# A change to a kernel

A Trainium2 kernel in raw Bass for eight cores. Each change is traced through the code before it is run; then its result is given, and at the end why.

## The inputs

From the reference program:

~~~python
kernel_name = 'mk_seq_postln_d1_jaxref_1024_5d4c30'
~~~

The reference program's inputs, by name, type and shape, before any split over the cores:

~~~text
L0_attn_hidden_states: float32 [16, 2048, 1024]
L0_attn_ln1_g: float32 [1024]
L0_attn_ln1_b: float32 [1024]
L0_attn_wq: float32 [1024, 1024]
L0_attn_bq: float32 [1024]
L0_attn_wk: float32 [1024, 1024]
L0_attn_bk: float32 [1024]
L0_attn_wv: float32 [1024, 1024]
L0_attn_bv: float32 [1024]
L0_attn_wproj: float32 [1024, 1024]
L0_attn_bproj: float32 [1024]
L0_attn_ln2_g: float32 [1024]
L0_attn_ln2_b: float32 [1024]
L0_attn_w1: float32 [1024, 4096]
L0_attn_b1: float32 [4096]
L0_attn_w2: float32 [4096, 1024]
L0_attn_b2: float32 [1024]
L0_ffn_router_w: float32 [8, 1024]
L0_ffn_Wg: float32 [8, 2816, 1024]
L0_ffn_Wu: float32 [8, 2816, 1024]
L0_ffn_Wd: float32 [8, 1024, 2816]
~~~

## The kernel

This version passes the check below. Parts that the changes do not touch are left out, as marked.

~~~python
import numpy as np
import ml_dtypes
from contextlib import ExitStack
import concourse.bass as bass
import concourse.mybir as mybir
from concourse.bass_utils import run_bass_kernel_spmd
from concourse.bass import IndirectOffsetOnAxis
from concourse.alu_op_type import AluOpType as ALU
F32 = mybir.dt.float32
BF16 = mybir.dt.bfloat16
I32 = mybir.dt.int32
U32 = mybir.dt.uint32
AF = mybir.ActivationFunctionType
AX = mybir.AxisListType
HID = 1024
HD = 64
EPS = 1e-5
E_EXP = 8
I_MOE = 2816
I_FFN = 4096
KB = 1024
TB = 128
SKIP = float(1 << 22)
NW1, NW2 = 11, 4
NWC = NW1 + NW2
def windows_for(S):
    return [(max(0, i - 128), min(S, i + 384)) for i in range(0, S, 256)]
def alpha_table(S):
    wins = windows_for(S)
    nw = len(wins)
    al = np.arange(256, dtype=np.float64) / 255.0
    row = np.zeros(512 * nw, dtype=np.float64)
    for w, (start, end) in enumerate(wins):
        L = end - start
        ov = 0 if w == 0 else 256
        for c in range(L):
            if c < ov:
                val = al[c]
            elif w < nw - 1 and c >= L - 256:
                val = 1.0 - al[c - (L - 256)]
# ... lines 41 to 47 stand in the diff
    NT = S // 128
    NFB = NSEQ * S // 512
    wins = windows_for(S)
    NW = len(wins)
    NTOK = NSEQ * S
    NTA = NTOK // 128
    NBLK = 2 * NTOK // TB + E_EXP - 1
    INFO_ROWS = E_EXP * NTOK + NBLK * TB
    NKB = NTOK // TB
    scale = float(HD) ** (-0.5)
    def din(name, shape, dt):
        return nc.dram_tensor(name, shape, dt, kind="ExternalInput").ap()
    x = din("x", [NSEQ, S, HID], F32)
    y = nc.dram_tensor("y", [NSEQ, S, HID], F32, kind="ExternalOutput").ap()
    wq = din("wq", [HID, HID], F32)
    wk = din("wk", [HID, HID], F32)
    wv = din("wv", [HID, HID], F32)
    wproj = din("wproj", [HID, HID], F32)
    w1 = din("w1", [HID, I_FFN], F32)
    w2 = din("w2", [I_FFN, HID], F32)
    router_t = din("router_t", [HID, E_EXP], F32)
    w_up = din("w_up", [E_EXP * NW1 * 128, 4096], F32)
# ... lines 70 to 78 stand in the diff
    d_b2 = din("c_b2", [128, HID], F32)
    d_bq = din("c_bq", [128, 8], F32)
    d_bk = din("c_bk", [128, 8], F32)
    d_b1 = din("c_b1", [128, 32], F32)
    d_tri = din("c_tri", [128, 128], BF16)
    d_iota = din("c_iota", [128, 320], F32)
# ... lines 85 to 96 left out
    ctx = ExitStack()
    with ctx:
        base = (nc.sbuf_base + 31) // 32 * 32
        def place(name, shape, dtype, offset):
            return nc.alloc_sbuf_tensor_at(name, list(shape), dtype, offset=base + offset)
        def sem(name):
            return ctx.enter_context(nc.semaphore(name))
        PB = 200 * KB
        ident = place("ident", [128, 128], BF16, PB)
        ones = place("ones", [128, 128], BF16, PB + 256)
        c_bq = place("c_bq", [128, 8], F32, PB + 512)
        c_bk = place("c_bk", [128, 8], F32, PB + 544)
        c_b1 = place("c_b1", [128, 32], F32, PB + 576)
        c_rt = place("c_rt", [128, 64], BF16, PB + 704)
        spot = {"at": PB + 960}
        def small(name, width, dtype):
# ... lines 113 to 119 stand in the diff
        lg4 = small("lg4", 32, F32)
        top8 = small("top8", 32, F32)
# ... lines 122 to 144 left out
        half_neg = small("half_neg", 4, F32)
# ... lines 146 to 150 left out
        kbk = small("kbk", 72, F32)
        same = small("same", 72, F32)
# ... lines 153 to 187 stand in the diff
        xn2T = place("xn2T", [128, 8 * 512], BF16, 160 * KB)
        xn2 = [place(f"xn2{b}", [128, HID], BF16, 168 * KB + b * 2 * KB) for b in range(2)]
# ... lines 190 to 201 left out
        outb = [place(f"outb{b}", [128, HID], F32, 164 * KB + b * 4 * KB) for b in range(2)]
        widx = place("widx", [128, NBLK * NWC], I32, 172 * KB)
# ... lines 204 to 244 stand in the diff
        s_pmm = sem("proj_mm")
        s_pev = sem("proj_out")
# ... lines 247 to 280 left out
        s_xg = [sem(f"x_in{b}") for b in range(2)]
# ... lines 282 to 296 left out
        def stage_end(eng, who):
            n = stages["n"].get(who, 0) + 1
# ... lines 299 to 462 stand in the diff
        NCU, NCD = E_EXP * NW1 * 2, E_EXP * NW2 * 11 // 4
# ... lines 464 to 565 stand in the diff
            for tt in range(NT):
                b, n = tt % 2, s * NT + tt
                sp.wait_ge(s_pev, 2 * n + 2)
                sp.dma_start(out=base_hbm[128 * n:128 * n + 128, :], in_=base_t[b][:]).then_inc(s_pst[b], 16)
                sp.dma_start(out=o_hbm[128 * n:128 * n + 128, :], in_=o_bf[b][:]).then_inc(s_pst[b], 16)
            for b in range(2):
                sp.wait_ge(s_pst[b], 32 * (s + 1) * NT // 2)
        def act_proj(a, s):
            for tt in range(NT):
                if tt >= 2:
                    a.wait_ge(s_pev, s * 2 * NT + 2 * (tt - 1))
                a.dma_start(out=x0t2[tt % 2][:], in_=x[s, 128 * tt:128 * tt + 128, :]).then_inc(s_xu[tt % 2], 16)
        def dve_proj(v, s):
            v.wait_ge(s_pc, 32 * (s + 1))
            v.tensor_add(c_pb2[:], c_bproj[:], c_b2c[:])
            for tt in range(NT):
                b = tt % 2
                v.wait_ge(s_xu[b], 16 * (s * NT // 2 + tt // 2 + 1))
# ... lines 584 to 586 left out
                for ob in range(2):
                    g = 2 * tt + ob
                    pk = (g + 1) % 2
                    lo, hi = 512 * ob, 512 * ob + 512
                    v.wait_ge(s_pmm, s * 2 * NT + g + 1)
                    if ob == 0 and s * NT + tt >= 2:
                        v.wait_ge(s_pst[b], 32 * (s * NT // 2 + tt // 2))
                    v.drain()
                    v.tensor_tensor(base_t[b][:, lo:hi], psb[pk][:], x0t2[b][:, lo:hi], ALU.add)
                    v.tensor_tensor(o_bf[b][:, lo:hi], psb[pk][:], xbA[b][:, lo:hi], ALU.add).then_inc(s_pev, 1)
        def pe_proj(t, s):
            t.wait_ge(s_wp, 16 * (s + 1))
            for g in range(2 * NT):
                tt, ob, pk = g // 2, g % 2, (g + 1) % 2
                if g >= 2:
                    t.wait_ge(s_pev, s * 2 * NT + g - 1)
# ... lines 603 to 607 left out
        def sp_ffn(sp):
            def o_rows(k):
                for ti in range(4):
                    n = 4 * k + ti
                    if k:
                        sp.wait_ge(s_xn, n - 3)
                    sp.dma_start(out=o_in[ti][:], in_=o_hbm[128 * n:128 * n + 128, :]).then_inc(s_oin[ti], 16)
            def base_rows(n):
                if n >= 3:
                    sp.wait_ge(s_rst[n % 3], 16 * (n // 3))
                    sp.wait_ge(s_x1b, n - 2)
# ... lines 619 to 872 left out
        def pool_ffn(g, bc_info):
# ... lines 874 to 880 left out
            def rstd2(k):
                g.wait_ge(s_var2, k + 1)
                g.tensor_tensor(rs2[:], var2[:], half_neg[:], ALU.pow).then_inc(s_rs2, 1)
            rstd2(0)
            for k in range(NFB):
# ... lines 886 to 889 left out
                for ti in range(4):
# ... lines 891 to 896 stand in the diff
        def dve_tables(v):
            def grid(t, b, e):
                return t[:, 0:b * e].rearrange("p (b e) -> p b e", b=b)
            blocks = c_iota[:, 48:48 + NBLK]
# ... lines 901 to 935 left out
            wv = grid(widf, NBLK, NWC)
# ... lines 937 to 948 left out
        def pool_moe(g, bc_info, bc_wu, bc_wd, bc_tok):
# ... lines 950 to 953 left out
            def down_in(b, c):
                at = NWC * b + NW1 + c
# ... lines 956 to 969 left out
            def sums_out(b):
                g.wait_ge(s_var, b + 1)
                g.tensor_tensor(rst[b % 2][:], var_e[b % 2][:], half_neg[:, 0:1], ALU.pow).then_inc(s_rstd, 1)
                g.indirect_dma_start(r_hbm, IndirectOffsetOnAxis(info_g[b % 4][:, 1:2], 0), rg[b % 2][:], None,
                                     bounds_check=bc_tok, oob_is_err=False).then_inc(s_rsc, 16)
            def rows_out(b):
                g.wait_ge(s_ob, b + 1)
# ... lines 977 to 983 stand in the diff
            rows_in(0)
# ... lines 985 to 1099 left out
        def dve_moe(v):
# ... lines 1101 to 1106 left out
            for b in range(NBLK):
# ... lines 1108 to 1128 left out
                v.tensor_scalar(var_e[b % 2][:], mv[b % 2][:, 1:2], EPS, None, ALU.add).then_inc(s_var, 1)
# ... lines 1130 to 1172 left out
        def pool_program(g):
# ... lines 1174 to 1177 left out
            for s in range(NSEQ):
                pool_qkv(g, s)
# ... lines 1180 to 1186 stand in the diff
            pool_moe(g, bc_info, bc_wu, bc_wd, bc_tok)
        @block.sync
        def sp_program(sp):
            for s in range(NSEQ):
                sp_qkv(sp, s)
                stage_end(sp, "sp")
                sp_att(sp, s)
                stage_end(sp, "sp")
                sp_proj(sp, s)
                stage_end(sp, "sp")
# ... lines 1197 to 1202 stand in the diff
    t[:, 0:32] = 128 * np.arange(32)[None, :] + p[:, None]
# ... lines 1204 to 1224 left out
def _prep_inputs(kw, shard_x, w_up, w_dn):
    bf = ml_dtypes.bfloat16
    rep = lambda a: np.ascontiguousarray(
        np.broadcast_to(np.asarray(a, np.float32), (128, a.shape[-1])))
    S = shard_x.shape[1]
    m = {
# ... lines 1231 to 1236 left out
        "w2": np.ascontiguousarray(kw["L0_attn_w2"], np.float32),
        "router_t": np.ascontiguousarray(kw["L0_ffn_router_w"].T, np.float32),
        "w_up": w_up,
        "w_dn": w_dn,
# ... lines 1241 to 1248 stand in the diff
        "c_bproj": rep(kw["L0_attn_bproj"]),
        "c_b2": rep(kw["L0_attn_b2"]),
        "c_bq": np.ascontiguousarray(
            np.asarray(kw["L0_attn_bq"], np.float32).reshape(8, 128).T),
# ... lines 1253 to 1260 left out
def kernel(**kw):
    x_full = np.asarray(kw["L0_attn_hidden_states"], np.float32)
    B, S, _ = x_full.shape
# ... lines 1264 to 1270 left out
~~~

## The check

Each version is built for the chip and then run in the instruction-level simulator with its race detector on. The run must end, and the outputs must be finite and agree with the reference within bounds. A version can fail by a data race, a semaphore race, a deadlock, NaN or inf, wrong values, a read of memory that it has not written, or a refusal by the build. The simulator fills memory that was never written with NaN and refuses most reads of bytes that still belong to an earlier tile.

## Change 1, to the kernel above

~~~diff
--- before.py
+++ after.py
@@ -41,7 +41,8 @@
             else:
                 val = 1.0
             row[512 * w + c] = val
-    out = np.broadcast_to(row.astype(np.float32), (128, 512 * nw))
+    row = np.concatenate([row[0:1024], row[512 * (nw - 1):]])
+    out = np.broadcast_to(row.astype(np.float32), (128, 1536))
     return np.ascontiguousarray(out.astype(ml_dtypes.bfloat16))
 def build_program(S=2048, NSEQ=2):
     nc = bass.Bass("TRN2", target_bir_lowering=False)
@@ -70,9 +71,9 @@
     w_dn = din("w_dn", [E_EXP * NW2 * 128, 5632], F32)
     d_ident = din("c_ident", [128, 128], BF16)
     d_ones = din("c_ones", [128, 128], BF16)
-    d_alpha = din("c_alpha", [128, 512 * NW], BF16)
-    d_ln1g = din("c_ln1g", [128, HID], F32)
-    d_ln1b = din("c_ln1b", [128, HID], F32)
+    d_alpha = din("c_alpha", [128, 1536], BF16)
+    d_sel = din("c_sel", [128, 32 * 128], BF16)
+    d_ln1 = din("c_ln1", [128, 16], F32)
     d_ln2 = din("c_ln2", [128, 16], F32)
     d_bv = din("c_bv", [128, HID], F32)
     d_bproj = din("c_bproj", [128, HID], F32)
@@ -113,7 +114,13 @@
             at = spot["at"]
             spot["at"] = at + (width * (2 if dtype is BF16 else 4) + 31) // 32 * 32
             return place(name, [128, width], dtype, at)
-        statb = small("statb", 80, F32)
+        c_ln1 = small("c_ln1", 16, F32)
+        mx = small("mx", 48, F32)
+        nm = [small(f"nm{b}", 128, BF16) for b in range(2)]
+        bst1 = small("bst1", 12, F32)
+        mv1 = [small(f"mv1{b}", 2, F32) for b in range(2)]
+        var1 = [small(f"var1{b}", 1, F32) for b in range(2)]
+        rs1 = [small(f"rs1{b}", 1, F32) for b in range(2)]
         c_tri = small("c_tri", 128, BF16)
         c_iota = small("c_iota", 320, F32)
         c_ln2 = small("c_ln2", 16, F32)
@@ -153,35 +160,32 @@
         wbs = small("wbs", 72, F32)
         wbd = small("wbd", 72, F32)
         vidx = small("vidx", 72, I32)
-        W0, W1, W3, W4, W5 = 0, 32 * KB, 96 * KB, 128 * KB, 160 * KB
-        xnT = place("xnT", [128, 8 * S], BF16, W0)
+        W1 = 32 * KB
+        xnT = place("xnT", [128, 8 * S], BF16, 0)
+        ctxT = place("ctx", [128, 8 * S], BF16, 0)
         qT = place("qT", [128, 8 * S], BF16, W1)
         kT = place("kT", [128, 8 * S], BF16, W1 + 32 * KB)
-        v_tm = place("v_tm", [128, NT * 1024], BF16, W3)
-        skipt = place("skipt", [128, INFO_ROWS * 4 // 128], I32, W4)
-        x0t = [place(f"x0t{b}", [128, HID], F32, W5 + b * 4 * KB) for b in range(4)]
-        xn_tmp = [place(f"xnt{b}", [128, HID], BF16, W5 + 16 * KB + b * 2 * KB) for b in range(2)]
-        sq_scr = place("sq", [128, HID], F32, W5 + 20 * KB)
-        c_ln1g = place("ln1g", [128, HID], F32, W5 + 24 * KB)
-        c_ln1b = place("ln1b", [128, HID], F32, W5 + 28 * KB)
-        c_bv = place("bv", [128, HID], F32, W5 + 32 * KB)
-        wbuf = [place(f"wbuf{b}", [128, 8 * 1024], BF16, W4 + b * 16 * KB) for b in range(2)]
-        ctxT = place("ctx", [128, 8 * S], BF16, W0)
-        expE = place("expE", [128, 2048], BF16, W4)
-        expO = place("expO", [128, 2048], BF16, W4 + 4 * KB)
-        wrow = place("wrow", [128, 512], BF16, W4 + 8 * KB)
-        wb_sb = place("wbsb", [128, 512], F32, W4 + 9 * KB)
-        tmp256 = place("tmp256", [128, 256], BF16, W4 + 11 * KB)
-        c_alpha = place("alpha", [128, 512 * NW], BF16, W4 + 12 * KB)
-        lnr = place("lnr", [128, 512], F32, W4 + 20 * KB)
+        v_aug = place("v_aug", [128, NT * 1536], BF16, 96 * KB)
+        wbuf = [place(f"wbuf{b}", [128, 8 * 1024], BF16, 144 * KB + b * 16 * KB) for b in range(2)]
+        skipt = place("skipt", [128, INFO_ROWS * 4 // 128], I32, 144 * KB)
+        x0t = [place(f"x0t{b}", [128, HID], F32, 176 * KB + b * 4 * KB) for b in range(3)]
+        xn1 = [place(f"xn1{b}", [128, HID], BF16, 188 * KB + b * 2 * KB) for b in range(2)]
+        c_bv = place("bv", [128, HID], F32, 192 * KB)
+        mT = place("mT", [128, S], BF16, 196 * KB)
+        ex = [[place(f"ex{b}{kt}", [128, 1024], BF16, (144 + 8 * b + 2 * kt) * KB) for kt in range(4)]
+              for b in range(2)]
+        c_sel = place("sel_row", [128, 32 * 128], BF16, 160 * KB)
+        c_alpha = place("alpha", [128, 1536], BF16, 168 * KB)
+        tmp256 = [place(f"tmp{b}", [128, 256], BF16, 171 * KB + b * 512) for b in range(2)]
+        rec = [place(f"rec{b}", [128, 512], F32, 172 * KB + b * 2 * KB) for b in range(2)]
+        wbufP = place("wbufP", [128, 8 * 1024], BF16, 176 * KB)
         base_t = [place(f"base{b}", [128, HID], F32, W1 + b * 4 * KB) for b in range(2)]
         o_bf = [place(f"obf{b}", [128, HID], BF16, W1 + 8 * KB + b * 2 * KB) for b in range(2)]
-        wbufP = place("wbufP", [128, 8 * 1024], BF16, W4)
-        x0t2 = [place(f"x0u{b}", [128, HID], F32, W5 + b * 4 * KB) for b in range(2)]
-        c_bproj = place("bproj", [128, HID], F32, W5 + 8 * KB)
-        c_b2c = place("b2c", [128, HID], F32, W5 + 12 * KB)
-        c_pb2 = place("pb2", [128, HID], F32, W5 + 16 * KB)
-        xbA = [place(f"xbA{b}", [128, HID], F32, W5 + 20 * KB + b * 4 * KB) for b in range(2)]
+        x0t2 = [place(f"x0u{b}", [128, HID], F32, W1 + 12 * KB + b * 4 * KB) for b in range(2)]
+        c_bproj = place("bproj", [128, HID], F32, W1 + 20 * KB)
+        c_b2c = place("b2c", [128, HID], F32, W1 + 24 * KB)
+        c_pb2 = place("pb2", [128, HID], F32, W1 + 28 * KB)
+        xbA = [place(f"xbA{b}", [128, HID], F32, W1 + 32 * KB + b * 4 * KB) for b in range(2)]
         w1s = place("w1s", [128, 8 * I_FFN], BF16, 0)
         w2s = place("w2s", [128, 32 * HID], BF16, 64 * KB)
         h1T = place("h1T", [128, 32 * 512], BF16, 128 * KB)
@@ -204,41 +208,40 @@
         widf = place("widf", [128, NBLK * NWC], F32, 177 * KB)
         cmp = place("cmp", [128, 640], F32, 182 * KB)
         cmpb = place("cmpb", [128, 640], F32, 185 * KB)
-        psb = [ctx.enter_context(nc.psum_tensor(f"pb{i}", [128, 512], F32)) for i in range(7)]
-        pbT = ctx.enter_context(nc.psum_tensor("pbT", [128, 1024], BF16))
-        pbX = [psb[6][:].bitcast(BF16), pbT[:]]
-        pbTv = pbT[:].rearrange("p (j t) -> p j t", j=8)
+        pp = [ctx.enter_context(nc.psum_tensor(f"pp{i}", [128, 1024], F32)) for i in range(4)]
+        psb = [pp[i // 2][:, 512 * (i % 2):512 * (i % 2) + 512] for i in range(8)]
+        pbT = psb[7].bitcast(BF16)
+        pbX = [psb[6].bitcast(BF16), pbT]
+        pbL = psb[3].bitcast(BF16)
+        mb = [pp[2 + b][:, 768:832].bitcast(BF16) for b in range(2)]
         s_stage = sem("stage_end")
         s_const = sem("const_in")
         s_zero = sem("skip_set")
         s_zst = sem("skip_stored")
         s_cv = [sem(f"converted{i}") for i in range(4)]
         s_rt = sem("router_w_in")
-        s_lnc = sem("ln_const_in")
-        s_lnsum = sem("ln_sum")
-        s_lnsq = sem("ln_sq")
-        s_lnm = sem("ln_mean")
-        s_lnmm = sem("ln_mean_sq")
-        s_lnv = sem("ln_var")
-        s_lnr = sem("ln_rstd")
-        s_x0 = [sem(f"x0_in{b}") for b in range(4)]
-        s_x0u = sem("x0_normed")
-        s_tmp = sem("tm_ready")
-        s_tr = sem("transposed")
-        s_trc = sem("transpose_out")
+        s_bv = sem("bv_in")
+        s_x0 = [sem(f"x0_in{b}") for b in range(3)]
+        s_var1 = sem("ln1_var")
+        s_rs1 = sem("ln1_rstd")
+        s_xn1 = sem("ln1_normed")
+        s_t0 = sem("ln1_transposed")
+        s_e0 = sem("ln1_transpose_out")
         s_w = [sem(f"w_in{b}") for b in range(2)]
         s_qkmm = sem("qkv_mm")
         s_qkev = sem("qk_out")
         s_vev = sem("v_out")
-        s_alpha = sem("alpha_in")
+        s_mxm = sem("row_scores_mm")
+        s_mxr = sem("row_max")
+        s_nm = sem("row_max_tile")
+        s_mtr = sem("row_max_transposed")
+        s_mte = sem("row_max_out")
+        s_ac = sem("att_const_in")
         s_sc = sem("score_mm")
         s_ex = sem("exp_out")
-        s_den = sem("den_mm")
-        s_ln = sem("den_ln")
-        s_wr = sem("wrow_exp")
-        s_wa = sem("wrow_alpha")
-        s_wb = sem("wb_mm")
-        s_ctx = sem("ctx_out")
+        s_av = sem("value_mm")
+        s_wr = sem("den_inverse")
+        s_ctx = sem("ctx_read")
         s_wp = sem("wproj_in")
         s_pc = sem("proj_const_in")
         s_xu = [sem(f"xu_in{b}") for b in range(2)]
@@ -299,164 +302,241 @@
             stages["n"][who] = n
             eng.drain().then_inc(s_stage, 1)
             eng.wait_ge(s_stage, 5 * n)
-        lns = {"pe": 0, "act": 0, "dve": 0}
-        def dve_ln_sum(v, k, col, ap):
-            v.tensor_reduce(statb[:, col:col + 1], ap, AX.X, ALU.add)
-        def act_ln_sq(a, col, ap, scr):
-            a.activation(scr[:], ap, AF.Square, accum_out=statb[:, 16 + col:17 + col]).then_inc(s_lnsq, 1)
-        def dve_ln_finish(v, n, k, sq_total):
-            v.drain()
-            v.tensor_scalar_mul(statb[:, 32:32 + n], statb[:, 0:n], 1.0 / HID).then_inc(s_lnm, 1)
-            v.wait_ge(s_lnsq, sq_total)
-            v.tensor_scalar(statb[:, 48:48 + n], statb[:, 16:16 + n], 1.0 / HID, EPS, ALU.mult, ALU.add)
-            v.wait_ge(s_lnmm, k)
-            v.drain()
-            v.tensor_sub(statb[:, 48:48 + n], statb[:, 48:48 + n], statb[:, 64:64 + n]).then_inc(s_lnv, 1)
-            v.wait_ge(s_lnr, k)
-        def act_ln_finish(a, n, k):
-            a.wait_ge(s_lnm, k)
-            a.activation(statb[:, 64:64 + n], statb[:, 32:32 + n], AF.Square).then_inc(s_lnmm, 1)
-            a.wait_ge(s_lnv, k)
-            a.drain()
-            a.activation(statb[:, 64:64 + n], statb[:, 48:48 + n], AF.Ln)
-            a.drain()
-            a.activation(statb[:, 48:48 + n], statb[:, 64:64 + n], AF.Exp, scale=-0.5).then_inc(s_lnr, 1)
-        def mean(col):
-            return statb[:, 32 + col:33 + col]
-        def rstd(col):
-            return statb[:, 48 + col:49 + col]
-        LN_SEQ = 1
-        SQ_SEQ = NT
-        TR_SEQ = NT
-        def pe_transpose(t, src, n):
-            if n > 1:
-                t.wait_ge(s_trc, n - 1)
-            for j in range(8):
-                i = t.transpose(pbT[:, 128 * j:128 * j + 128], src[:, 128 * j:128 * j + 128], ident[:])
-            i.then_inc(s_tr, 1)
-        def dve_transpose_out(v, dst, cols, tt, n):
-            v.wait_ge(s_tr, n)
-            v.tensor_copy(dst[:].rearrange("p (j t) -> p j t", j=8)[:, :, cols * tt:cols * tt + cols],
-                          pbTv).then_inc(s_trc, 1)
+        def key_block(j):
+            return max(0, 256 * j - 128), min(S, 256 * j + 128)
+        NKV = S // 256 + 1
+        NF = 16 * NT
+        def x_in(n):
+            return s_x0[n % 3], 16 * (n // 3 + 1)
+        def fills(G):
+            if G < 32:
+                return (0, 0) if G < 16 else (G - 16, G - 15)
+            return min(NF, 16 + 4 * (G - 32)), min(NF, 20 + 4 * (G - 32))
         def sp_qkv(sp, s):
             if s == 0:
                 for dst, src in ((ident, d_ident), (ones, d_ones), (c_bq, d_bq), (c_bk, d_bk),
-                                 (c_b1, d_b1), (c_tri, d_tri), (c_iota, d_iota), (c_ln2, d_ln2)):
+                                 (c_b1, d_b1), (c_tri, d_tri), (c_iota, d_iota), (c_ln2, d_ln2), (c_ln1, d_ln1)):
                     sp.dma_start(out=dst[:], in_=src).then_inc(s_const, 16)
-            for dst, src in ((c_ln1g, d_ln1g), (c_ln1b, d_ln1b), (c_bv, d_bv)):
-                sp.dma_start(out=dst[:], in_=src).then_inc(s_lnc, 16)
-            for i in range(2 * NT):
-                b = i % 4
-                if i >= 4:
-                    j = i - 4
-                    if j < NT:
-                        sp.wait_ge(s_lnsum, s * NT + j + 1)
-                        sp.wait_ge(s_lnsq, s * SQ_SEQ + j + 1)
-                    else:
-                        sp.wait_ge(s_x0u, s * NT + j - NT + 1)
-                tt = i % NT
-                sp.dma_start(out=x0t[b][:], in_=x[s, 128 * tt:128 * tt + 128, :]).then_inc(s_x0[b], 16)
-        def x0_wait(eng, s, i):
-            eng.wait_ge(s_x0[i % 4], 16 * (s * NT // 2 + i // 4 + 1))
+            for tt in range(NT):
+                n = s * NT + tt
+                if n >= 3:
+                    sp.wait_ge(s_xn1, n - 2)
+                sp.dma_start(out=x0t[n % 3][:], in_=x[s, 128 * tt:128 * tt + 128, :]).then_inc(s_x0[n % 3], 16)
+                if tt == 3:
+                    sp.dma_start(out=c_bv[:], in_=d_bv).then_inc(s_bv, 16)
+            sp.wait_ge(s_qkmm, s * 96 + 64)
+            sp.dma_start(out=c_sel[:], in_=d_sel).then_inc(s_ac, 16)
+            sp.dma_start(out=c_alpha[:], in_=d_alpha).then_inc(s_ac, 16)
         def dve_qkv(v, s):
+            def stats(tt):
+                n = s * NT + tt
+                b = n % 2
+                v.wait_ge(*x_in(n))
+                for h in range(2):
+                    v.bn_stats(bst1[:, 6 * h:6 * h + 6], x0t[n % 3][:, 512 * h:512 * h + 512])
+                v.drain()
+                v.bn_aggr(mv1[b][:], bst1[:])
+                v.drain()
+                v.tensor_scalar(var1[b][:], mv1[b][:, 1:2], EPS, None, ALU.add).then_inc(s_var1, 1)
+            def norm(tt):
+                n = s * NT + tt
+                b = n % 2
+                v.wait_ge(s_rs1, n + 1)
+                if n >= 2:
+                    v.wait_ge(s_t0, n - 1)
+                v.tensor_scalar(xn1[b][:], x0t[n % 3][:], mv1[b][:, 0:1], rs1[b][:],
+                                ALU.subtract, ALU.mult).then_inc(s_xn1, 1)
+            def row_max(f):
+                t, h = f // 16, f % 16
+                j = (t + 1) // 2
+                v.wait_ge(s_mxm, s * NF + f + 1)
+                if 2 <= j <= NKV - 3:
+                    v.tensor_reduce(mx[:, 3 * h:3 * h + 3], pp[2 + f % 2][:, 0:768].rearrange("p (b k) -> p b k", b=3),
+                                    AX.X, ALU.max).then_inc(s_mxr, 1)
+                    return
+                for part in range(0 if j else 1, 3 if j < NKV - 1 else 2):
+                    lo, hi = (e - (256 * j - 384) for e in key_block(j - 1 + part))
+                    i = v.tensor_reduce(mx[:, 3 * h + part:3 * h + part + 1], pp[2 + f % 2][:, lo:hi], AX.X, ALU.max)
+                i.then_inc(s_mxr, 1)
+            def row_max_tile(t):
+                n, j = s * NT + t, (t + 1) // 2
+                parts = mx[:].rearrange("p (h b) -> p h b", b=3)
+                dst = nm[n % 2][:].rearrange("p (r a h) -> p r a h", r=2, a=4)
+                if n >= 2:
+                    v.wait_ge(s_mtr, n - 1)
+                v.drain()
+                for part in range(0 if j else 1, 2 if j < NKV - 1 else 1):
+                    i = v.tensor_tensor(dst[:, :, (j - 1 + part) % 2, :],
+                                        parts[:, :, part].unsqueeze(1).broadcast_to([128, 2, 16]),
+                                        parts[:, :, part + 1].unsqueeze(1).broadcast_to([128, 2, 16]), ALU.max)
+                i.then_inc(s_nm, 1)
+                v.drain()
+            def v_out(g):
+                tt, ob = g // 2, g % 2
+                dst = v_aug[:, 1536 * tt + 768 * ob:1536 * tt + 768 * ob + 768]
+                v.wait_ge(s_qkmm, s * 96 + 64 + g + 1)
+                v.tensor_tensor(dst.rearrange("p (h a d) -> p h a d", h=4, a=3)[:, :, 0:3:2, :],
+                                psb[(64 + g) % 3].rearrange("p (h a d) -> p h a d", h=4, a=2),
+                                c_bv[:, 512 * ob:512 * ob + 512].rearrange("p (h a d) -> p h a d", h=4, a=2),
+                                ALU.add).then_inc(s_vev, 1)
             if s == 0:
                 v.memset(half_neg[:], -0.5)
                 v.memset(skipt[:], int(SKIP)).then_inc(s_zero, 1)
-            for tt in range(NT):
-                x0_wait(v, s, tt)
-                v.tensor_reduce(statb[:, tt:tt + 1], x0t[tt % 4][:], AX.X, ALU.add).then_inc(s_lnsum, 1)
-            dve_ln_finish(v, NT, s * LN_SEQ + 1, s * SQ_SEQ + NT)
-            v.wait_ge(s_lnc, 48 * (s + 1))
-            for tt in range(NT):
-                x0_wait(v, s, NT + tt)
-                v.drain()
-                v.tensor_scalar(sq_scr[:], x0t[tt % 4][:], mean(tt), rstd(tt),
-                                ALU.subtract, ALU.mult).then_inc(s_x0u, 1)
-                v.drain()
-                v.tensor_tensor(sq_scr[:], sq_scr[:], c_ln1g[:], ALU.mult)
-                if tt >= 2:
-                    v.wait_ge(s_tr, s * TR_SEQ + tt - 1)
-                v.drain()
-                v.tensor_tensor(xn_tmp[tt % 2][:], sq_scr[:], c_ln1b[:], ALU.add).then_inc(s_tmp, 1)
-                dve_transpose_out(v, xnT, 128, tt, s * TR_SEQ + tt + 1)
-            for g in range(2 * NT):
-                tt, ob, pk = g // 2, g % 2, (64 + g + 1) % 4
-                v.wait_ge(s_qkmm, s * 96 + 64 + g + 1)
-                v.tensor_tensor(v_tm[:, 1024 * tt + 512 * ob:1024 * tt + 512 * ob + 512], psb[pk][:],
-                                c_bv[:, 512 * ob:512 * ob + 512], ALU.add).then_inc(s_vev, 1)
+                for b in range(2):
+                    v.memset(nm[b][:], 0.0)
+            stats(0)
+            for tt in range(4):
+                if tt < 3:
+                    stats(tt + 1)
+                norm(tt)
+            v.wait_ge(s_bv, 16 * (s + 1))
+            for G in range(96):
+                tb, i = G // 16, G % 16
+                if tb < 3 and i % 4 == 0:
+                    stats(4 * tb + 4 + i // 4)
+                if tb < 3 and i % 4 == 2:
+                    norm(4 * tb + 4 + i // 4)
+                if G > 64:
+                    v_out(G - 65)
+                for f in range(*fills(G)):
+                    row_max(f)
+                    if f % 16 == 15:
+                        row_max_tile(f // 16)
+            v_out(31)
         def act_qkv(a, s):
+            def ln1_out(tt):
+                n = s * NT + tt
+                a.wait_ge(s_t0, n + 1)
+                for kk in range(8):
+                    lo = S * kk + 128 * tt
+                    i = a.activation(xnT[:, lo:lo + 128], pbL[:, 128 * kk:128 * kk + 128], AF.Identity,
+                                     bias=c_ln1[:, 8 + kk:9 + kk], scale=c_ln1[:, kk:kk + 1])
+                i.then_inc(s_e0, 1)
+            def row_max_out(t):
+                n = s * NT + t
+                a.wait_ge(s_mtr, n + 1)
+                a.activation(mT[:, 128 * t:128 * t + 128], mb[t % 2], AF.Copy).then_inc(s_mte, 1)
             if s == 0:
                 a.wait_ge(s_zero, 1)
                 a.dma_start(out=info_hbm.rearrange("(p n) f -> p (n f)", p=128), in_=skipt[:]).then_inc(s_zst, 16)
-            for tt in range(NT):
-                x0_wait(a, s, tt)
-                a.drain()
-                act_ln_sq(a, tt, x0t[tt % 4][:], sq_scr)
-            act_ln_finish(a, NT, s * LN_SEQ + 1)
-            if s == 0:
-                a.wait_ge(s_const, 16 * 8)
-            for g in range(64):
-                dst, bias = (qT, c_bq) if g < 32 else (kT, c_bk)
-                j, tb, pk = (g % 32) // 4, g % 4, (g + 1) % 4
-                a.wait_ge(s_qkmm, s * 96 + g + 1)
-                a.activation(dst[:, S * j + 512 * tb:S * j + 512 * tb + 512], psb[pk][:], AF.Identity,
-                             bias=bias[:, j:j + 1]).then_inc(s_qkev, 1)
+                a.wait_ge(s_const, 16 * 9)
+            for tt in range(4):
+                ln1_out(tt)
+            for G in range(96):
+                tb, i = G // 16, G % 16
+                if G < 64:
+                    dst, bias = (qT, c_bq) if i < 8 else (kT, c_bk)
+                    j = i % 8
+                    a.wait_ge(s_qkmm, s * 96 + G + 1)
+                    a.activation(dst[:, S * j + 512 * tb:S * j + 512 * tb + 512], psb[G % 3], AF.Identity,
+                                 bias=bias[:, j:j + 1]).then_inc(s_qkev, 1)
+                if tb < 3 and i % 4 == 3:
+                    ln1_out(4 * tb + 4 + i // 4)
+                if G >= 34 and G % 4 == 2 and (G - 34) // 4 < NT - 1:
+                    row_max_out((G - 34) // 4)
+            row_max_out(NT - 1)
         def pool_qkv(g, s):
             if s == 0:
                 g.dma_start(out=c_rt[:].rearrange("p (kk e) -> p kk e", kk=8),
                             in_=router_t.rearrange("(kk p) e -> p kk e", p=128)).then_inc(s_rt, 16)
                 g.wait_ge(s_zst, 16)
-            for b, src in ((0, wq), (1, wk), (0, wv)):
-                if src is wv:
-                    g.wait_ge(s_qkmm, s * 96 + 32)
+            def w_in(b, src):
                 g.dma_start(out=wbuf[b][:].rearrange("p (kk o) -> p kk o", kk=8),
                             in_=src.rearrange("(kk p) o -> p kk o", p=128)).then_inc(s_w[b], 16)
+            w_in(0, wq)
+            w_in(1, wk)
+            c = s * (NCQ + NCA)
+            for tt in range(NT):
+                n = s * NT + tt
+                g.wait_ge(s_var1, n + 1)
+                g.tensor_tensor(rs1[n % 2][:], var1[n % 2][:], half_neg[:, 0:1], ALU.pow).then_inc(s_rs1, 1)
+                if s == 0 and tt == 3:
+                    g.memset(v_aug[:].rearrange("p (h a d) -> p h a d", a=3, d=64)[:, :, 1, :], 1.0)
+                if tt >= 4:
+                    for i in range(3):
+                        convert(g, c + 3 * (tt - 4) + i)
+            g.wait_ge(s_qkmm, s * 96 + 56)
+            w_in(0, wv)
+            for i in range(3 * (NT - 4), NCQ):
+                convert(g, c + i)
         def pe_qkv(t, s):
+            def ln1_rows(tt):
+                n = s * NT + tt
+                t.wait_ge(s_xn1, n + 1)
+                if n:
+                    t.wait_ge(s_e0, n)
+                for j in range(8):
+                    i = t.transpose(pbL[:, 128 * j:128 * j + 128], xn1[n % 2][:, 128 * j:128 * j + 128], ident[:])
+                i.then_inc(s_t0, 1)
+            def row_scores(f):
+                tt, h = f // 16, f % 16
+                j, r, c0, dst = (tt + 1) // 2, 64 * (h % 2), S * (h // 2), pp[2 + f % 2]
+                n = s * NF + f
+                if n >= 2:
+                    t.wait_ge(s_mxr, n - 1)
+                first, at = max(0, 256 * j - 384), 256 * j - 384
+                mid, last = min(S, 256 * j + 128), min(S, 256 * j + 384)
+                i = t.matmul(dst[:, first - at:mid - at], qT[r:r + 64, c0 + 128 * tt:c0 + 128 * tt + 128],
+                             kT[r:r + 64, c0 + first:c0 + mid], start=True, stop=True)
+                if j < NKV - 1:
+                    i = t.matmul(dst[:, 512:512 + last - mid], qT[r:r + 64, c0 + 128 * tt:c0 + 128 * tt + 128],
+                                 kT[r:r + 64, c0 + mid:c0 + last], start=True, stop=True)
+                i.then_inc(s_mxm, 1)
+            def row_max_rows(tt):
+                n = s * NT + tt
+                t.wait_ge(s_nm, n + 1)
+                if n >= 2:
+                    t.wait_ge(s_mte, n - 1)
+                t.transpose(mb[tt % 2], nm[n % 2][:], ident[:]).then_inc(s_mtr, 1)
             if s == 0:
-                t.wait_ge(s_const, 16 * 8)
-            for tt in range(NT):
-                t.wait_ge(s_tmp, s * NT + tt + 1)
-                pe_transpose(t, xn_tmp[tt % 2], s * TR_SEQ + tt + 1)
-            t.wait_ge(s_trc, s * TR_SEQ + NT)
-            for g in range(96):
-                pk = (g + 1) % 4
-                if g == 0:
+                t.wait_ge(s_const, 16 * 9)
+            for tt in range(4):
+                ln1_rows(tt)
+            for G in range(96):
+                tb, i, pk = G // 16, G % 16, G % 3
+                if i == 0 and tb < 4:
+                    t.wait_ge(s_e0, s * NT + 4 * tb + 4)
+                if G == 0:
                     t.wait_ge(s_w[0], 16 * (2 * s + 1))
-                if g == 32:
+                if G == 8:
                     t.wait_ge(s_w[1], 16 * (s + 1))
-                if g == 64:
+                if G == 64:
                     t.wait_ge(s_w[0], 16 * (2 * s + 2))
-                if g >= 68:
-                    t.wait_ge(s_vev, s * 32 + g - 67)
-                elif g >= 4:
-                    t.wait_ge(s_qkev, s * 64 + g - 3)
+                if G >= 67:
+                    t.wait_ge(s_vev, s * 32 + G - 66)
+                elif G >= 3:
+                    t.wait_ge(s_qkev, s * 64 + G - 2)
+                f, fend = fills(G)
+                if f < fend and G % 16 == 0:
+                    t.wait_ge(s_qkev, s * 64 + min(64, G))
                 for kk in range(8):
-                    if g < 64:
-                        j, tb, wb = (g % 32) // 4, g % 4, wbuf[g // 32]
-                        i = t.matmul(psb[pk][:], wb[:, 1024 * kk + 128 * j:1024 * kk + 128 * j + 128],
+                    if G < 64:
+                        wb, j = wbuf[i // 8], i % 8
+                        m = t.matmul(psb[pk], wb[:, 1024 * kk + 128 * j:1024 * kk + 128 * j + 128],
                                      xnT[:, S * kk + 512 * tb:S * kk + 512 * tb + 512],
                                      start=(kk == 0), stop=(kk == 7))
                     else:
-                        tt, ob = (g - 64) // 2, g % 2
-                        i = t.matmul(psb[pk][:], xnT[:, S * kk + 128 * tt:S * kk + 128 * tt + 128],
+                        tt, ob = (G - 64) // 2, G % 2
+                        m = t.matmul(psb[pk], xnT[:, S * kk + 128 * tt:S * kk + 128 * tt + 128],
                                      wbuf[0][:, 1024 * kk + 512 * ob:1024 * kk + 512 * ob + 512],
                                      start=(kk == 0), stop=(kk == 7))
-                i.then_inc(s_qkmm, 1)
+                    if kk == 7:
+                        m.then_inc(s_qkmm, 1)
+                    if kk % 2 and f < fend:
+                        if f >= 16 and f % 16 == 8:
+                            row_max_rows(f // 16 - 1)
+                        row_scores(f)
+                        f += 1
+                if tb < 3 and i % 4 == 3:
+                    ln1_rows(4 * tb + 4 + i // 4)
+            row_max_rows(NT - 1)
         units = [(w, hp) for w in range(NW) for hp in range(8)]
         NU = len(units)
         ktiles = [(end - start) // 128 for start, end in wins]
-        exps_by = np.concatenate([[0], np.cumsum([2 * ktiles[w] for w, hp in units])]).astype(int).tolist()
-        def bank_free(s, u, kt):
-            n = ktiles[units[u][0]]
-            if kt >= 2:
-                return s * exps_by[-1] + exps_by[u] + 2 * (kt - 1)
-            if u == 0:
-                return 0
-            m = ktiles[units[u - 1][0]]
-            last = m - 1 if (m - 1) % 2 == kt % 2 else m - 2
-            return s * exps_by[-1] + exps_by[u - 1] + 2 * (last + 1)
+        tiles_to = np.concatenate([[0], np.cumsum([ktiles[w] for w, hp in units])]).astype(int).tolist()
+        NS = tiles_to[-1]
         def sp_att(sp, s):
-            sp.dma_start(out=c_alpha[:], in_=d_alpha).then_inc(s_alpha, 16)
+            pass
         w_up2, wub2 = (w.rearrange("r (a c) -> (r a) c", c=2048) for w in (w_up, wub_hbm))
         w_dn2, wdb2 = (w.rearrange("r (a c) -> (r a) c", c=512) for w in (w_dn, wdb_hbm))
         w_dn2, wdb2 = (w.rearrange("(q a) c -> q (a c)", a=4) for w in (w_dn2, wdb2))
@@ -464,102 +544,118 @@
         w12 = [(w1b_hbm.rearrange("r (a c) -> (r a) c", c=2048), w1.rearrange("r (a c) -> (r a) c", c=2048)),
                (w2b_hbm.rearrange("(q a) c -> q (a c)", a=2), w2.rearrange("(q a) c -> q (a c)", a=2))]
         NCF = 32
-        NCV = (NCF + NCU + NCD) // NSEQ
+        NCV = NCF + NCU + NCD
+        NCF3 = 3
+        NCQ = 46
+        NCA = (NCV - NCF3 * NTA) // NSEQ - NCQ
+        def convert(g, i):
+            if i >= 4:
+                g.wait_ge(s_cv[i % 4], 16 * (i // 4))
+            if i < NCF:
+                (dst, src), r = w12[i // 16], 128 * (i % 16)
+            elif i < NCF + NCU:
+                dst, src, r = wub2, w_up2, 128 * (i - NCF)
+            else:
+                dst, src, r = wdb2, w_dn2, 128 * (i - NCF - NCU)
+            g.dma_start(out=dst[r:r + 128, :], in_=src[r:r + 128, :]).then_inc(s_cv[i % 4], 16)
         def pool_att(g, s):
-            for i in range(s * NCV, (s + 1) * NCV):
-                if i >= 4:
-                    g.wait_ge(s_cv[i % 4], 16 * (i // 4))
-                if i < NCF:
-                    (dst, src), r = w12[i // 16], 128 * (i % 16)
-                elif i < NCF + NCU:
-                    dst, src, r = wub2, w_up2, 128 * (i - NCF)
+            g.dma_start(out=wbufP[:].rearrange("p (kk o) -> p kk o", kk=8),
+                        in_=wproj.rearrange("(kk p) o -> p kk o", p=128)).then_inc(s_wp, 16)
+            for i in range(NCA):
+                convert(g, s * (NCQ + NCA) + NCQ + i)
+        def pe_att(t, s):
+            def scores(u, kt):
+                w, hp = units[u]
+                start, end = wins[w]
+                L, c0, n = end - start, S * hp + start, s * NS + tiles_to[u] + kt
+                dst = pp[n % 2]
+                if n >= 2:
+                    t.wait_ge(s_ex, n - 1)
+                for r in range(2):
+                    k = 128 * (16 * (w % 2) + 2 * hp + r)
+                    t.matmul(dst[:, 512 * r:512 * r + L], c_sel[64 * r:64 * r + 64, k:k + 128],
+                             mT[64 * r:64 * r + 64, start:end], start=True, stop=False)
+                for r in range(2):
+                    i = t.matmul(dst[:, 512 * r:512 * r + L], kT[64 * r:64 * r + 64, c0 + 128 * kt:c0 + 128 * kt + 128],
+                                 qT[64 * r:64 * r + 64, c0:c0 + L], start=False, stop=True)
+                i.then_inc(s_sc, 1)
+            def values(u, kt):
+                w, hp = units[u]
+                start, end = wins[w]
+                L, n = end - start, s * NU + u
+                if kt == 0 and n >= 2:
+                    t.wait_ge(s_ctx, n - 1)
+                t.wait_ge(s_ex, s * NS + tiles_to[u] + kt + 1)
+                for r in range(2):
+                    at = 1536 * (start // 128 + kt) + 192 * hp + 64 * r
+                    i = t.matmul(pp[2 + n % 2][:, 512 * r:512 * r + L], v_aug[:, at:at + 128],
+                                 ex[n % 2][kt][:, 512 * r:512 * r + L], start=(kt == 0), stop=(kt == ktiles[w] - 1))
+                if kt == ktiles[w] - 1:
+                    i.then_inc(s_av, 1)
+            t.wait_ge(s_ac, 32 * (s + 1))
+            for u, (w, hp) in enumerate(units):
+                before = ktiles[units[u - 1][0]] if u else 0
+                scores(u, 0)
+                scores(u, 1)
+                for kt in range(min(2, before)):
+                    values(u - 1, kt)
+                for kt in range(2, ktiles[w]):
+                    scores(u, kt)
+                    if kt < before:
+                        values(u - 1, kt)
+                for kt in range(ktiles[w], before):
+                    values(u - 1, kt)
+            for kt in range(ktiles[units[-1][0]]):
+                values(NU - 1, kt)
+        def act_att(a, s):
+            def inverse(u, step):
+                L = wins[units[u][0]][1] - wins[units[u][0]][0]
+                n = s * NU + u
+                b = n % 2
+                if step == 0:
+                    a.wait_ge(s_av, n + 1)
+                    if n >= 2:
+                        a.wait_ge(s_ctx, n - 1)
+                    a.activation(rec[b][0:64, 0:L], pp[2 + b][64:128, 0:L], AF.Ln)
+                    a.activation(rec[b][64:128, 0:L], pp[2 + b][0:64, 512:512 + L], AF.Ln)
                 else:
-                    dst, src, r = wdb2, w_dn2, 128 * (i - NCF - NCU)
-                g.dma_start(out=dst[r:r + 128, :], in_=src[r:r + 128, :]).then_inc(s_cv[i % 4], 16)
-        def pe_att(t, s):
+                    a.drain()
+                    a.activation(rec[b][:, 0:L], rec[b][:, 0:L], AF.Exp, scale=-1.0).then_inc(s_wr, 1)
+            for u, (w, hp) in enumerate(units):
+                L, n = wins[w][1] - wins[w][0], s * NU + u
+                for kt in range(ktiles[w]):
+                    m = s * NS + tiles_to[u] + kt
+                    if kt == 0 and n >= 2:
+                        a.wait_ge(s_av, n - 1)
+                    a.wait_ge(s_sc, m + 1)
+                    a.activation(ex[n % 2][kt][:].rearrange("p (r q) -> p r q", r=2)[:, :, 0:L],
+                                 pp[m % 2][:].rearrange("p (r q) -> p r q", r=2)[:, :, 0:L], AF.Exp,
+                                 scale=scale).then_inc(s_ex, 1)
+                    if u >= 2 and kt < 2:
+                        inverse(u - 2, kt)
+            for u in (NU - 2, NU - 1):
+                inverse(u, 0)
+                inverse(u, 1)
+        def dve_att(v, s):
+            v.wait_ge(s_ac, 32 * (s + 1))
             for u, (w, hp) in enumerate(units):
                 start, end = wins[w]
-                L, nkt, c0 = end - start, ktiles[w], S * hp + start
-                n = s * NU + u
-                for kt in range(nkt):
-                    if u or kt >= 2:
-                        t.wait_ge(s_ex, bank_free(s, u, kt))
-                    t.matmul(psb[kt % 2][:, 0:L], kT[0:64, c0 + 128 * kt:c0 + 128 * kt + 128],
-                             qT[0:64, c0:c0 + L], start=True, stop=True)
-                    t.matmul(psb[2 + kt % 2][:, 0:L], kT[64:128, c0 + 128 * kt:c0 + 128 * kt + 128],
-                             qT[64:128, c0:c0 + L], start=True, stop=True).then_inc(s_sc, 1)
-                if n:
-                    t.wait_ge(s_ctx, n)
-                t.wait_ge(s_ex, s * exps_by[-1] + exps_by[u + 1])
-                for par, ex in ((0, expE), (1, expO)):
-                    for kt in range(nkt):
-                        hcol = 1024 * (start // 128 + kt) + 64 * (2 * hp + par)
-                        t.matmul(psb[4][64 * par:64 * par + 64, 0:L], v_tm[:, hcol:hcol + 64],
-                                 ex[:, 512 * kt:512 * kt + L], start=(kt == 0), stop=(kt == nkt - 1),
-                                 tile_position=(0, 64 * par))
-                if n:
-                    t.wait_ge(s_ln, n)
-                for par, ex in ((0, expE), (1, expO)):
-                    for kt in range(nkt):
-                        i = t.matmul(psb[5][32 * par:32 * par + 1, 0:L], ones[:, 0:1],
-                                     ex[:, 512 * kt:512 * kt + L], start=(kt == 0), stop=(kt == nkt - 1),
-                                     tile_position=(0, 32 * par))
-                i.then_inc(s_den, 1)
-                t.wait_ge(s_wa, n + 1)
-                for par in range(2):
-                    r = 32 * par
-                    i = t.matmul(psb[6][64 * par:64 * par + 64, 0:L], ones[r:r + 1, 0:64], wrow[r:r + 1, 0:L],
-                                 start=True, stop=True, tile_position=(32 * par, 64 * par))
-                i.then_inc(s_wb, 1)
-        def act_att(a, s):
-            sc = 0
-            for u, (w, hp) in enumerate(units):
-                L, nkt = wins[w][1] - wins[w][0], ktiles[w]
-                n = s * NU + u
-                if n:
-                    a.wait_ge(s_den, n)
-                for kt in range(nkt):
-                    sc += 1
-                    a.wait_ge(s_sc, s * exps_by[-1] // 2 + sc)
-                    a.activation(expE[:, 512 * kt:512 * kt + L], psb[kt % 2][:, 0:L], AF.Exp,
-                                 scale=scale).then_inc(s_ex, 1)
-                    a.activation(expO[:, 512 * kt:512 * kt + L], psb[2 + kt % 2][:, 0:L], AF.Exp,
-                                 scale=scale).then_inc(s_ex, 1)
-                a.wait_ge(s_den, n + 1)
-                for r in (0, 32):
-                    i = a.activation(lnr[r:r + 1, 0:L], psb[5][r:r + 1, 0:L], AF.Ln)
-                i.then_inc(s_ln, 1)
-                if n:
-                    a.wait_ge(s_wb, n)
-                a.drain()
-                for r in (0, 32):
-                    i = a.activation(wrow[r:r + 1, 0:L], lnr[r:r + 1, 0:L], AF.Exp, scale=-1.0)
-                i.then_inc(s_wr, 1)
-        def dve_att(v, s):
-            v.wait_ge(s_alpha, 16 * (s + 1))
-            for u, (w, hp) in enumerate(units):
-                start, end = wins[w]
-                L = end - start
-                ov = 0 if w == 0 else 256
-                n = s * NU + u
+                L, ov, n = end - start, 0 if w == 0 else 256, s * NU + u
+                b, al, cc = n % 2, 512 * (0 if w == 0 else 1 if w < NW - 1 else 2), S * hp + start
                 v.wait_ge(s_wr, n + 1)
-                for r in (0, 32):
-                    i = v.tensor_tensor(wrow[r:r + 1, 0:L], wrow[r:r + 1, 0:L],
-                                        c_alpha[r:r + 1, 512 * w:512 * w + L], ALU.mult)
-                i.then_inc(s_wa, 1)
-                v.wait_ge(s_wb, n + 1)
-                v.tensor_copy(wb_sb[:, 0:L], psb[6][:, 0:L])
-                cc = S * hp + start
-                v.drain()
-                i = v.tensor_tensor(ctxT[:, cc + ov:cc + L], psb[4][:, ov:L], wb_sb[:, ov:L], ALU.mult)
-                if w > 0:
-                    v.tensor_tensor(tmp256[:], psb[4][:, 0:256], wb_sb[:, 0:256], ALU.mult)
+                v.tensor_tensor(rec[b][:, 0:L], rec[b][:, 0:L], c_alpha[:, al:al + L], ALU.mult)
+                v.drain()
+                if w:
+                    for r in (0, 64):
+                        v.tensor_tensor(tmp256[b][r:r + 64, :], pp[2 + b][r:r + 64, 8 * r:8 * r + 256],
+                                        rec[b][r:r + 64, 0:256], ALU.mult)
+                for r in (0, 64):
+                    i = v.tensor_tensor(ctxT[r:r + 64, cc + ov:cc + L], pp[2 + b][r:r + 64, 8 * r + ov:8 * r + L],
+                                        rec[b][r:r + 64, ov:L], ALU.mult)
+                i.then_inc(s_ctx, 1)
+                if w:
                     v.drain()
-                    i = v.tensor_tensor(ctxT[:, cc:cc + 256], ctxT[:, cc:cc + 256], tmp256[:], ALU.add)
-                i.then_inc(s_ctx, 1)
-        def pool_proj(g, s):
-            g.dma_start(out=wbufP[:].rearrange("p (kk o) -> p kk o", kk=8),
-                        in_=wproj.rearrange("(kk p) o -> p kk o", p=128)).then_inc(s_wp, 16)
+                    v.tensor_tensor(ctxT[:, cc:cc + 256], ctxT[:, cc:cc + 256], tmp256[b][:], ALU.add)
         def sp_proj(sp, s):
             sp.dma_start(out=c_bproj[:], in_=d_bproj).then_inc(s_pc, 16)
             sp.dma_start(out=c_b2c[:], in_=d_b2).then_inc(s_pc, 16)
@@ -891,6 +987,8 @@
                     n = 4 * k + ti
                     g.wait_ge(s_var3, n + 1)
                     g.tensor_tensor(rst[n % 2][:], var_e[n % 2][:], half_neg[:, 0:1], ALU.pow).then_inc(s_rs3, 1)
+                    for i in range(NCF3 * n, NCF3 * n + NCF3):
+                        convert(g, NSEQ * (NCQ + NCA) + i)
             scatter(NFB - 1)
             for b in range(2):
                 g.wait_ge(s_scat[b], 16 * 8 * NFB // 2)
@@ -977,7 +1075,7 @@
                 g.indirect_dma_start(y_rows, IndirectOffsetOnAxis(info_g[b % 4][:, 2:3], 0), outb[b % 2][:], None,
                                      bounds_check=bc_tok, oob_is_err=False).then_inc(s_ysc[b % 2], 16)
             for i in range(4):
-                g.wait_ge(s_cv[i], 16 * (2 * NCV // 4))
+                g.wait_ge(s_cv[i], 16 * (NCV // 4))
             g.wait_ge(s_tab, 1)
             info_in(0)
             info_in(1)
@@ -1180,7 +1278,6 @@
                 stage_end(g, "pool")
                 pool_att(g, s)
                 stage_end(g, "pool")
-                pool_proj(g, s)
                 stage_end(g, "pool")
             pool_ffn(g, bc_info)
             stage_end(g, "pool")
@@ -1197,6 +1294,12 @@
             sp_ffn(sp)
             stage_end(sp, "sp")
     return nc
+def sel_table():
+    t = np.zeros((128, 32, 128), np.float32)
+    for k in range(32):
+        t[k, k, :] = -1.0
+        t[64 + k, k, :] = -1.0
+    return np.ascontiguousarray(t.reshape(128, 32 * 128).astype(ml_dtypes.bfloat16))
 def iota_table(ntok):
     t = np.zeros((128, 320), np.float32)
     p = np.arange(128)
@@ -1241,8 +1344,9 @@
         "c_ident": np.eye(128, dtype=np.float32).astype(bf),
         "c_ones": np.ones((128, 128), dtype=np.float32).astype(bf),
         "c_alpha": alpha_table(S),
-        "c_ln1g": rep(kw["L0_attn_ln1_g"]),
-        "c_ln1b": rep(kw["L0_attn_ln1_b"]),
+        "c_sel": sel_table(),
+        "c_ln1": np.ascontiguousarray(np.concatenate(
+            [np.asarray(kw[k], np.float32).reshape(8, 128).T for k in ("L0_attn_ln1_g", "L0_attn_ln1_b")], axis=1)),
         "c_ln2": np.ascontiguousarray(np.concatenate(
             [np.asarray(kw[k], np.float32).reshape(8, 128).T for k in ("L0_attn_ln2_g", "L0_attn_ln2_b")], axis=1)),
         "c_bv": rep(kw["L0_attn_bv"]),
~~~

### Trace

1. The diff, hunk by hunk.
- `alpha_table` keeps three rows, and `c_alpha` becomes [128,1536]. `c_sel` and `c_ln1` are new.
- `small` tiles: `statb` goes; `c_ln1`, `mx`, `nm`, `bst1`, `mv1`, `var1`, `rs1` come.
- SBUF map: `v_aug` at 96 KB, `wbuf` at 144 KB, `ex`, `c_sel`, `c_alpha`, `tmp256`, `rec`, `wbufP`, and the projection buffers from `W1`.
- PSUM: four [128,1024] tensors `pp`, with views `psb`, `pbT`, `pbL`, `mb`. Semaphores are renamed to match.
- QKV: LN1 through bn_stats and Pool pow, plus a row-max pass (`row_scores`, `row_max`, `row_max_tile`, `row_max_rows`, `row_max_out`).
- Attention: `c_sel` subtracts the maximum, and ones columns in `v_aug` give the denominator.
- `convert` is spread over QKV, attention and FFN; `pool_proj` goes.
- Host: `sel_table`, `c_ln1`.

2. Do the convert counts agree? NCU = 176, NCD = 88, NCV = 296, NTA = 32. NCA = (296-96)/2-46 = 54. Per sequence, QKV issues 3*12 = 36 and then 36..45, and attention issues 54. FFN issues 200..295. Each of four semaphores sees 74 increments, which is `16 * (NCV // 4)`. W1/W2 pieces (i<32) are issued in the first QKV. Pool keeps three `stage_end` calls per sequence.

3. Do live SBUF tiles overlap? `v_aug` is 48 KB, 96..144. `wbuf` is 144..176, `x0t` 176..188, `xn1` 188..192, `c_bv` 192..196, `mT` 196..200. `skipt` shares 144 KB with `wbuf[0]`, but Pool waits `s_zst` before `w_in`. `c_sel` and `c_alpha` (160..171) lie in `wbuf[1]`, whose last reader is group 63, and SP waits `s * 96 + 64`. Loading `wv` waits 56, and the last `wq` group is G=55. `wbufP` loads after the QKV stage. The small area grows by about 0.7 KB; its total cannot be formed.

4. LN1 handshakes. DVE runs stats(0), stats(1), norm(0), stats(2), so `var1[b]` is rewritten only after norm two tiles earlier waited for Pool. `x0t` reload waits `s_xn1 >= n-2`, which covers tile n-3. `xn1[b]` waits for transpose n-2. `bst1`, `mv1` have drains between write and read. At G=15 PE transposes tile 7 after `s_e0 >= 7`, which ACT gives at G=11. No cycle.

5. Are q and k present when `row_scores` reads them? G=16..31 does tile 0, with keys to 384, after `s_qkev` 16 (512 tokens). G=32 starts tile 1, with keys to 640, after 32 groups (1024 tokens). G=48..63 does tiles 5..8, with keys to 1408, after 48 (1536 tokens). At G=64 and later all 64 are in. fills reaches 256 at G=91. Closed.

6. Row-max indices. Tile 0 has j=0: scores at columns 384:512 and 512:768, parts 1 and 2 written and only those read. Tile 15 has j=8: parts 0 and 1. Tile 5 has j=3: 0:768. `nm` index 64r+16a+h matches `k = 128 * (16 * (w % 2) + 2 * hp + r)`. The a=2,3 columns are zero from `v.memset(nm[b][:], 0.0)`, so no NaN enters the `c_sel` product.

7. Attention. `scores` n waits `s_ex >= n-1`, so tile n-2 has left `pp[n%2]`. `values` n waits `s_ctx >= n-1`. `ex` reuse waits `s_av >= n-1`. ACT's inverse(u-2) sits in unit u and PE issues values(u-2) in iteration u-1: no cycle. For r=0 the ones fill output partitions 64..127, and for r=1 partitions 0..63; the two `Ln` lines cross them over, and DVE reads context at `8*r` = 0 or 512. Each r has its own bank, so a `start=True` does not clear the other group's bits. The `rec` Ln-to-Exp and multiply-to-use steps have drains.

8. V columns: `[:, :, 0:3:2, :]` writes the value columns, and Pool's memset writes the middle 64. The bytes are disjoint and a stage boundary precedes the read.

9. PSUM in the row-max pass. `mb = [pp[2 + b][:, 768:832].bitcast(BF16) ...]`. A bank holds 512 fp32, so columns 512..1023 of `pp[2]` are bank 5 and of `pp[3]` bank 7. `row_scores` writes `dst[:, 512:512 + last - mid]` in that same bank. Is the `mb` use ordered against it?

10. Trace t=0 in sequence 0. At G=34, fills gives 24..27. At kk=1, f=24: `row_max_rows(0)` waits `s_nm >= 1` and transposes into `mb[0]`, bank 5, with `s_mtr` to 1. Next in PE order comes `row_scores(24)`: dst is `pp[2]`, its only wait is `s_mxr >= 23`, and its second matmul writes bank 5 columns 512:768 (tile 1, j=1). Meanwhile ACT, after `a.wait_ge(s_mtr, n + 1)`, reads `mb[0]` from bank 5, all 128 partitions. The increment it makes, `s_mte`, is waited on only by the transpose two tiles later. Nothing orders ACT's read with matmul 24, or with 26.

11. Is DVE also exposed? The transpose itself does not wait for `s_mxr`; the preceding `row_scores(23)` waited for 22, so row_max(21) is done. Row_max(22), which reads `pp[2]` columns 512:768 in bank 5, may still be running when the transpose writes bank 5. DVE's reduce of f=24 can also meet ACT's read of `mb[0]`. The same pattern repeats at later tiles, for example t=1: `mb[1]` is in bank 7 and f=41 writes `pp[3]`.

12. Are disjoint columns a defence? The Trainium skill's PSUM page says that two different engines on one bank and quadrant collide even at disjoint columns, including reads against reads, and that the hardware does not arbitrate. It asks for semaphores by bank and quadrant. Byte-wise the accesses do not overlap, so a checker working on bytes only would not flag this place.

13. Elsewhere in QKV, `psb[G%3]` uses banks 0..2 and `pbL` bank 3, each handed over by `s_qkev`, `s_vev`, `s_t0` or `s_e0`. In attention every bank is handed over whole.

14. Weighing: indices, SBUF lifetimes, counts and waits close. The one fault found is that `mb` shares banks 5 and 7 with the row scores, with PE, ACT and DVE unordered there. It is possible from the first QKV pass and repeats for most tiles. The forecast is a PSUM bank conflict; the main doubt is whether the detector judges by bank or by bytes.

Verdict before the run: it fails with a data race (chance of passing: 45 in 100).

### Result

The version failed with a data race.

~~~text
PsumBankConflict: PSUM bank conflict (core 0): DVE READ(pp2) and the earlier PE WRITE(pp2) both use PSUM bank 5, partitions 0-31, and nothing orders them: the earlier instruction is PE instruction #419 and engine DVE is only synchronized with PE instructions through #412.
Prior Instruction I-703 :  PE Matmult out=[dt.bfloat16@pp2_set+1536:[[2048, 128], [1, 128]]] in=[dt.bfloat16@ident_43_set:[[128, 128], [1, 128]], dt.bfloat16@nm0_51_set:[[128, 128], [1, 128]]] start_tensor_calc=True stop_tensor_calc=True is_transpose=True tile_size=(128, 128) tile_position=(0, 0)  update:S[row_max_transposed]++1
Current Instruction I-34404 : DVE TensorReduce out=[dt.float32@mx_50_set+20:[[48, 128], [1, 1]]] in=[dt.float32@pp2_set+512:[[1024, 128], [1, 256]]] op=AluOpType.max axis=AxisListType.X  update:S[row_max]++1
~~~

## Trying a fix

Step 11 found this: the read at pp2_set+512 writing mx+20 is row_max(22), part 2, and the write at pp2_set+1536 is the tile 0 transpose from nm0. Both use bank 5. A repair needs a bank without row scores; bank 3, with PE and ACT handshakes, also avoids step 10's race.

~~~diff
--- before.py
+++ after.py
@@ -214,5 +214,5 @@
         pbX = [psb[6].bitcast(BF16), pbT]
         pbL = psb[3].bitcast(BF16)
-        mb = [pp[2 + b][:, 768:832].bitcast(BF16) for b in range(2)]
+        mb = [pbL[:, 128 * b:128 * b + 128] for b in range(2)]
         s_stage = sem("stage_end")
         s_const = sem("const_in")
@@ -464,4 +464,6 @@
                 n = s * NT + tt
                 t.wait_ge(s_xn1, n + 1)
+                if tt >= 12:
+                    t.wait_ge(s_mte, s * NT + tt - 11)
                 if n:
                     t.wait_ge(s_e0, n)
@@ -486,6 +488,7 @@
                 n = s * NT + tt
                 t.wait_ge(s_nm, n + 1)
-                if n >= 2:
-                    t.wait_ge(s_mte, n - 1)
+                t.wait_ge(s_e0, s * NT + min(NT, 12 + tt))
+                if n:
+                    t.wait_ge(s_mte, n)
                 t.transpose(mb[tt % 2], nm[n % 2][:], ident[:]).then_inc(s_mtr, 1)
             if s == 0:
~~~

Bank 3 then has only PE writes and ACT reads in QKV, each write waiting for every earlier read. At G=34 the transpose needs 12 LN1 outputs, finished by ACT at G=31; LN1 tile 12 at G=35 needs the row-max output of G=34. Later tiles shift by four groups, so no cycle appears. No memory is added. The main risk is a later fault that the stopped run had not reached. Chance of passing: 77 in 100.

The patched version passed the check.

The passing run confirms that bank 3 with these waits clears the conflict and closes no cycle; it was not run on a chip. It tests no hunk alone. The patch cures the fault and keeps the change, giving up overlap of successive row-max transposes and of these with LN1 transposes. "A repair needs a bank without row scores" is too strong: PE, DVE and ACT could be ordered in banks 5 and 7 if ACT's read moved ahead of its group wait.

## Why change 1 failed

The PSUM page's rule decides: two engines on one bank × quadrant need an order, even at disjoint columns. Before the change, QKV handed over whole banks: `psb[pk]` by `s_qkev` or `s_vev`, `pbT` by `s_tr` and `s_trc`. A chip would be harmed whenever the accesses overlap: that page measures `PSUM_COLLISION` and lost or wrong data for such pairings.

The trace in hindsight. The forecast was right, and step 11's overlap of the transpose with row_max(22) decided it.

Two claims about tile 0 are false. Step 10 says that nothing orders ACT's read with matmuls 24 and 26, and step 11 says that the reduce of f=24 can meet that read. Before `row_max_out(0)`, ACT at G=34 runs `a.wait_ge(s_qkmm, s * 96 + G + 1)`, which only the kk=7 projection matmul of group 34 satisfies. PE issues matmuls 24 and 26 before that one, and `row_scores(26)` had waited for `s_mxr` 25, which covers the reduce of f=24. What stays unordered with ACT's read begins with the reduce of f=26 and the matmul of f=28. Step 11's example for t=1 fails in the same way against ACT's read: PE issues matmul 41 before the kk=7 projection matmul of group 38, for which ACT waits before `row_max_out(1)`; the first later row-score write to bank 7 that stays unordered with that read is matmul 43. From tile 8, at G=66, ACT no longer has that group wait.

The result settles step 14's doubt: the detector judges by bank. No conflict with ACT's read was reported. In the patched version ACT reads bank 3 instead, and `s_mte` orders that read before the next PE transpose there.

To carry over. When a change puts a small PSUM view in spare columns of a bank that other engines use, check every access to that bank × quadrant for order. Count which increment the last wait before the new write covers.
